# A change to a kernel

A Trainium2 kernel in raw Bass. Each change is traced through the code before it is run; then its result is given, and at the end why.

## The inputs

From the reference program:

~~~python
kernel_name = 'mk_seq_preln_d1_jaxref_r8_b6d8a0'
~~~

The reference program's inputs, by name, type and shape:

~~~text
L0_attn_x: float32 [16, 512, 128]
L0_attn_wq: float32 [128, 128]
L0_attn_wk: float32 [128, 128]
L0_attn_wv: float32 [128, 128]
L0_attn_wo: float32 [128, 128]
L0_ffn_wqkv: float32 [2, 128, 1536]
L0_ffn_q_scale: float32 [2, 64]
L0_ffn_k_scale: float32 [2, 64]
L0_ffn_wo: float32 [2, 512, 128]
L0_ffn_ln_g: float32 [2, 128]
L0_ffn_ln_b: float32 [2, 128]
L0_ffn_w1: float32 [2, 128, 682]
L0_ffn_b1: float32 [2, 682]
L0_ffn_w2: float32 [2, 341, 128]
L0_ffn_b2: float32 [2, 128]
~~~

## The kernel

This version passes the check below. Parts that the changes do not touch are left out, as marked.

~~~python
from contextlib import ExitStack
import numpy as np
import concourse.bass as bass
from concourse import mybir
ALU = mybir.AluOpType
ACT = mybir.ActivationFunctionType
AX = mybir.AxisListType
F32 = mybir.dt.float32
BF16 = mybir.dt.bfloat16
P = 128
B, S, D = 16, 512, 128
NT = S // P
LANES = 2
PAIRS = B // LANES
EPS = 1e-5
H1, E1 = 16, 8
VW = E1 + 1
SPLIT = 3
# ... lines 19 to 23 left out
L = 2
H2, E2, WIN = 8, 64, 64
INNER = H2 * E2
PAIR2 = H2 // 2
KEYS = WIN + P
UNITS = NT * PAIR2
HID = int(D * 4 * 2 / 3)
# ... lines 31 to 36 stand in the diff
        self.n, self.uses = n, uses
    def at(self, i, k=1, use=0):
        return i * (self.uses * self.n) + use * self.n + k
class Landed:
    def __init__(self, nc, ctx, name, n=1):
        self.sem = ctx.enter_context(nc.semaphore(name))
        self.n = n
    def before(self, i):
        return i * (16 * self.n)
    def now(self, i):
        return i * (16 * self.n) + 16 * self.n
class Chain:
    def __init__(self, nc, ctx, name, per_pair):
        self.sem = ctx.enter_context(nc.semaphore(name))
        self.per_pair, self.count = per_pair, 0
    def mark(self, ins):
        ins.then_inc(self.sem, 1)
        self.count += 1
        return self.count
    def wait(self, eng, i, mark):
        eng.wait_ge(self.sem, i * self.per_pair + mark)
    def link(self, eng, i, ins):
        self.wait(eng, i, self.mark(ins))
def build(nc, t, out):
    with ExitStack() as ctx:
        def sb(name, shape, dt=F32):
            return ctx.enter_context(nc.sbuf_tensor(name, shape, dt))
        def signal(name, n=1, uses=1):
            return Signal(nc, ctx, name, n, uses)
        def landed(name, n=1):
            return [Landed(nc, ctx, f"{name}{z}", n) for z in range(LANES)]
# ... lines 68 to 75 left out
        cos1 = sb("cos1", [P, S])
        sin1 = sb("sin1", [P, S])
        w1st = sb("w1st", [P, 6, P])
# ... lines 79 to 87 left out
        nhalf = sb("nhalf", [P, 2 * H2])
        X = [sb(f"X{z}", [P, NT, D]) for z in range(LANES)]
        Z = [sb(f"Z{z}", [P, NT, D]) for z in range(LANES)]
# ... lines 91 to 99 stand in the diff
        rec1 = [sb(f"rec1{z}", [P, NT, 4]) for z in range(LANES)]
# ... lines 101 to 106 stand in the diff
        QT = [sb(f"QT{z}", [P, 2, PAIR2, P]) for z in range(LANES)]
        VPB = [sb(f"VPB{z}", [P, 3, PAIR2, P]) for z in range(LANES)]
# ... lines 109 to 114 left out
        arr = [sb(f"arr{z}", [P, 8192]) for z in range(LANES)]
        QA = [a[:, 0:4096].bitcast(BF16).rearrange("p (h s) -> p h s", h=H1) for a in arr]
# ... lines 117 to 119 left out
        RS = [a[:, 2048:3072].rearrange("p (w c) -> p w c", w=2) for a in arr]
        QR = [a[:, 3072:4096].rearrange("p (w c) -> p w c", w=2) for a in arr]
        PR = [a[:, 4096:4864].rearrange("p (b h c) -> p b h c", b=2, h=2) for a in arr]
        PM = [a[:, 6144:6656].rearrange("p (b c) -> p b c", b=2) for a in arr]
# ... lines 124 to 137 stand in the diff
        parts_dram = [nc.dram_tensor(f"parts{z}", (2, SPLIT * E1, H1 * S), BF16, kind="Internal").ap()
                      for z in range(LANES)]
        consts = ctx.enter_context(nc.semaphore("consts"))
# ... lines 141 to 152 stand in the diff
        rope_sum = signal("rope_sum", n=2)
        part_hi = signal("part_hi", n=2)
        part_res = signal("part_res", n=2)
        part_mid = signal("part_mid", n=2)
        parts = signal("parts", n=2)
        stored = [landed("stored_q"), landed("stored_k")]
        laid = landed("laid", 2 * SPLIT + 1)
# ... lines 160 to 172 left out
        x1_ready = signal("x1_ready")
# ... lines 174 to 200 left out
        z_acc = signal("z_acc", n=NT, uses=L)
# ... lines 202 to 210 left out
        y_out = landed("y_out")
# ... lines 212 to 215 left out
        def _(sp):
# ... lines 217 to 227 left out
            ):
                sp.dma_start(dst, src).then_inc(consts, 16)
            for l in range(L):
                for c, (c0, w) in enumerate(CH):
                    sp.dma_start(w2[0:w, l, c, :], t["w2"][l, c0:c0 + w, :]).then_inc(consts, 16)
                sp.dma_start(rot[:, l, :, :, :], t["rot"]).then_inc(consts, 16)
# ... lines 234 to 253 stand in the diff
                                src = parts_dram[z][0, a * E1:(a + 1) * E1, :]
                                src = src.rearrange("(o p) c -> o p c", o=1).to_broadcast([SPLIT, E1, H1 * S])
                                dst = QA[z][r0:r0 + SPLIT * E1, :, :]
                            else:
                                src = parts_dram[z][1]
# ... lines 259 to 269 stand in the diff
                    sp.dma_start(out[batch].rearrange("(t p) d -> p t d", p=P),
                                 XN[z][:, :, :]).then_inc(y_out[z].sem, 16)
            for z in range(LANES):
                sp.wait_ge(y_out[z].sem, 1 + 16 * PAIRS)
        @block.tensor
        def _(pe):
            pe.wait_ge(consts, 16 * (N_CONST + L * 8))
            pe.wait_ge(made, N_MADE)
            def turn(dst, src, n=NT):
# ... lines 279 to 304 stand in the diff
                        for r in range(NT):
                            qt = NT - 1 - r
# ... lines 307 to 309 left out
                            last = pe.matmul(region[z][:, c0 + w - P:c0 + w], identb[:, :], causal[:, :],
                                             start=False, stop=True)
                        last.then_inc(scored.sem[z], 1)
                for z in range(LANES):
# ... lines 314 to 318 left out
                    last.then_inc(nm_tr.sem[z], 1)
# ... lines 320 to 341 left out
                for h in range(H1):
                    for z in range(LANES):
                        if h == 0:
                            pe.wait_ge(maxed.sem[z], maxed.at(i, H1))
                            pe.wait_ge(nm_laid[z].sem, nm_laid[z].now(i))
                        else:
                            pe.wait_ge(exped.sem[z], exped.at(i, h))
                        for kt in range(NT):
# ... lines 350 to 352 left out
                            last = pe.matmul(region[z][:, c0:c0 + P], identb[:, :], causal_t[:, :],
                                             start=False, stop=True)
                        last.then_inc(scored_t.sem[z], 1)
# ... lines 356 to 361 left out
                for z in range(LANES):
                    pe.wait_ge(mg_ready.sem[z], mg_ready.at(i, 4))
# ... lines 364 to 370 stand in the diff
                    last.then_inc(wo_done.sem[z], 1)
                def project_qk(l, tt):
                    for z in range(LANES):
# ... lines 374 to 378 left out
                        for n in range(2):
                            mm = pe.matmul(bank[z][n], ZT[z][:, tt * P:(tt + 1) * P],
                                           wqkv[:, l, n * INNER:(n + 1) * INNER], start=True, stop=True)
                        mm.then_inc(qk_done.sem[z], 1)
# ... lines 383 to 430 left out
                def attend(l, u):
                    tt, j = u // PAIR2, u % PAIR2
                    for z in range(LANES):
# ... lines 434 to 441 left out
                        if tt:
                            mm = pe.matmul(dst, VPB[z][:, (tt - 1) % 3, j, :], PT[z][:, u % 2, 2 * P:3 * P],
                                           start=False, stop=True)
                        mm.then_inc(pv2.sem[z], 1)
                def merge(l, tt):
                    for z in range(LANES):
                        pe.wait_ge(ot_ready.sem[z], ot_ready.at(i, PAIR2 * (tt + 1), l))
                        if tt + 2 < NT:
                            pe.wait_ge(rot_done.sem[z], rot_done.at(i, tt + 3, l))
                        for j in range(PAIR2):
                            mm = pe.matmul(bank[z][1][:, 0:D], OT[z][:, j, :], wo2[:, l, j, :],
                                           start=(j == 0), stop=(j == PAIR2 - 1))
                        mm.then_inc(wo2_done.sem[z], 1)
# ... lines 455 to 461 stand in the diff
                    project_qk(l, 0)
                    project_v(l, 0)
                    turn_q(l, 0)
                    turn_k(l, 0)
                    for tt in range(NT):
                        for k in range(PAIR2):
# ... lines 468 to 475 left out
                            if k == 2 and tt < NT - 1:
                                project_v(l, tt + 1)
# ... lines 478 to 489 stand in the diff
                        pe.matmul(bank[z][2][:, 0:NT * 64], shift[:, :], Z[z][:, :, 64:128], start=True, stop=True)
# ... lines 491 to 500 stand in the diff
                    for z in range(LANES):
                        for c, (c0, w) in enumerate(CH):
# ... lines 503 to 506 left out
                    for z in range(LANES):
                        pe.wait_ge(hid.sem[z], hid.at(i, 3, l))
                        for tt in range(NT):
                            for c, (c0, w) in enumerate(CH):
                                mm = pe.matmul(bank[z][3][:, tt * P:(tt + 1) * P], G[z][0:w, c, tt * P:(tt + 1) * P],
                                               w2[0:w, l, c, :], start=(c == 0), stop=(c == 2))
                        mm.then_inc(down_mm.sem[z], 1)
        @block.vector
        def _(v):
            v.wait_ge(consts, 16 * (N_CONST + L * 8))
            for l in range(L):
                for n in range(4):
                    m = v.tensor_tensor(rot[:, l, n, :, :], rot[:, l, n, :, :],
                                        scl[:, l, n:n + 1, :].to_broadcast([P, NT, E2]), ALU.mult)
            m.then_inc(tables, 1)
# ... lines 522 to 582 stand in the diff
                        for r in range(NT):
                            c0, w = SEG[r]
                            ins = v.tensor_reduce(nmax[z][:, NT - 1 - r, h:h + 1], region[z][:, c0:c0 + w], AX.X,
                                                  ALU.max, negate=True)
                        ins.then_inc(maxed.sem[z], 1)
                for z in range(LANES):
# ... lines 589 to 593 left out
                    v.tensor_tensor(nparts[z][:, :, 2 * H1:3 * H1], nres[z][:, :, :], nparts[z][:, :, 1 * H1:2 * H1],
                                    ALU.subtract).then_inc(nm_parts.sem[z], 1)
                for g in range(4):
                    for z in range(LANES):
# ... lines 598 to 600 left out
                        for half in range(2):
                            c = (2 * half + 2 * z) % 4
                            dst = MG[z][:, :, (4 * g + 2 * half) * E1:(4 * g + 2 * half + 2) * E1]
                            ins = v.tensor_tensor(dst.rearrange("p t (c e) -> p t c e", c=2),
                                                  heads[:, :, c:c + 2, 0:E1],
                                                  rec1[z][:, :, c:c + 2].unsqueeze(3).to_broadcast([P, NT, 2, E1]),
# ... lines 607 to 620 stand in the diff
                            v.wait_ge(qk_done.sem[z], qk_done.at(i, tt + 1, l))
# ... lines 622 to 629 left out
                        for s in range(2):
                            o, n = 32 * s, 32 * (1 - s)
                            ins = v.tensor_tensor(
                                ds[:, :, o:o + 32], src[:, :, n:n + 32],
                                rot[:, l, 2 * w + 1, tt:tt + 1, o:o + 32].to_broadcast([P, H2, 32]), ALU.mult)
                        ins.then_inc((rot_done if w else q_rot).sem[z], 1)
# ... lines 636 to 678 left out
                def add_heads(l, tt):
                    for z in range(LANES):
                        v.wait_ge(wo2_done.sem[z], wo2_done.at(i, tt + 1, l))
                        v.tensor_tensor(Z[z][:, tt, :], bank[z][1][:, 0:D], Z[z][:, tt, :],
                                        ALU.add).then_inc(z_acc.sem[z], 1)
                for l in range(L):
# ... lines 685 to 690 left out
                    for tt in range(NT):
                        for k in range(PAIR2):
# ... lines 693 to 702 left out
                            if tt >= 1 and k == 2:
# ... lines 704 to 716 stand in the diff
                            v.wait_ge(gelu.sem[z], gelu.at(i, c + 1, l))
                            v.scalar_tensor_tensor(out=G[z][0:w, c, :], in0=bank[z][c][0:w, :],
                                                   scalar=b1[0:w, l, 0, c:c + 1], in1=G[z][0:w, c, :],
                                                   op0=ALU.add, op1=ALU.mult).then_inc(hid.sem[z], 1)
                    for z in range(LANES):
                        v.wait_ge(down_mm.sem[z], down_mm.at(i, 1, l))
                        v.wait_ge(z_b2.sem[z], z_b2.at(i, 1, l))
                        zf = Z[z][:, :, :].rearrange("p t d -> p (t d)")
                        v.tensor_tensor(zf, bank[z][3], zf, ALU.add).then_inc(z_out.sem[z], 1)
# ... lines 726 to 754 stand in the diff
                def evacuate(g):
                    for z in range(LANES):
                        a.wait_ge(pv_done.sem[z], pv_done.at(i, 2 * g + 2))
                        a.copy(U[z], bank[z][3]).then_inc(u_ready.sem[z], 1)
                for h in range(H1):
# ... lines 760 to 764 left out
                                     scale=SCALE1).then_inc(exped.sem[z], 1)
# ... lines 766 to 772 stand in the diff
                        if tt:
# ... lines 774 to 777 left out
                def v_over(l, tt):
                    for z in range(LANES):
                        a.wait_ge(v_done.sem[z], v_done.at(i, tt + 1, l))
                        if tt > 1:
                            a.wait_ge(pv2.sem[z], pv2.at(i, (tt - 1) * PAIR2, l))
# ... lines 783 to 785 left out
                        a.copy(VPB[z][0:64, tt % 3, :, 0:64], last64[:, :, 0, :]).then_inc(v2_ready.sem[z], 1)
                def k_over(l, tt):
                    for z in range(LANES):
                        a.wait_ge(k_tr.sem[z], k_tr.at(i, tt + 1, l))
                        a.copy(KT[z][:, :, WIN + tt * P:WIN + (tt + 1) * P],
                               bank[z][0].rearrange("p (j q) -> p j q", j=PAIR2)).then_inc(kt_ready.sem[z], 1)
# ... lines 792 to 816 left out
                for l in range(L):
                    for z in range(LANES):
                        a.wait_ge(zt_tr.sem[z], zt_tr.at(i, 1, l))
                        a.copy(ZT[z][0:64, :], bank[z][0][0:64, :])
                        a.copy(ZT[z][64:128, 1:S], bank[z][0][64:128, 0:S - 1]).then_inc(zt_ready.sem[z], 1)
# ... lines 822 to 824 left out
                    for tt in range(NT):
                        for k in range(PAIR2):
# ... lines 827 to 832 left out
                            if tt < NT - 1:
                                if k == 0:
                                    squares(l, tt + 1)
                                if k == 2:
# ... lines 837 to 847 stand in the diff
                        for c, (c0, w) in enumerate(CH):
                            a.wait_ge(gate_mm.sem[z], gate_mm.at(i, c + 1, l))
                            a.activation(G[z][0:w, c, :], bank[z][1 + c][0:w, :], ACT.Gelu,
                                         bias=b1[0:w, l, 1, c:c + 1]).then_inc(gelu.sem[z], 1)
        @block.gpsimd
        def _(g):
            for z in range(LANES):
                g.memset(XN[z][:, 0, 0:1], 0.0).then_inc(y_out[z].sem, 1)
# ... lines 856 to 858 left out
                g.memset(QT[z][:, :, :, :], 0.0).then_inc(made, 1)
# ... lines 860 to 873 stand in the diff
                            g.wait_ge(q_rot.sem[z], q_rot.at(i, tt + 1, l))
                            if tt:
                                g.wait_ge(q_tr.sem[z], q_tr.at(i, tt, l))
                            g.tensor_tensor(QR[z][:, 0, :], RC[z][:, 0, :], RS[z][:, 0, :], ALU.add).then_inc(q_ready.sem[z], 1)
# ... lines 878 to 880 left out
                        for z in range(LANES):
                            g.wait_ge(ss_ready.sem[z], ss_ready.at(i, tt + 1, l))
                            if tt > 1:
                                g.wait_ge(exp2.sem[z], exp2.at(i, (tt - 1) * PAIR2, l))
                            g.tensor_tensor(inv[z][:, tt % 2, :], ss[z][:, :], nhalf[:, :], ALU.pow).then_inc(inv_ready.sem[z], 1)
# ... lines 886 to 888 left out
                            g.tensor_tensor(QR[z][:, 1, :].rearrange("p (h e) -> p h e", h=H2),
# ... lines 890 to 899 stand in the diff
    f = np.float32
    bf = mybir.dt.np(BF16)
    q, k = np.arange(P)[:, None], np.arange(P)[None, :]
# ... lines 903 to 928 left out
def kernel(**inputs):
# ... lines 930 to 936 left out
    swapped = np.roll(np.arange(E2), E2 // 2)
    b1 = np.zeros((P, L, 2, 3), a["f_b1"].dtype)
    for c, (c0, w) in enumerate(CH):
# ... lines 940 to 946 stand in the diff
        "lgb": np.stack([a["f_ln_g"].T, a["f_ln_b"].T], axis=2),
        "scl": np.stack([a["f_q_scale"], a["f_q_scale"][:, swapped], a["f_k_scale"], a["f_k_scale"][:, swapped]], axis=1),
# ... lines 949 to 957 left out
~~~

## The check

Each version is built for the chip and then run in the instruction-level simulator with its race detector on. The run must end, and the outputs must be finite and agree with the reference within bounds. A version can fail by a data race, a semaphore race, a deadlock, NaN or inf, wrong values, a read of memory that it has not written, or a refusal by the build. The simulator fills memory that was never written with NaN and refuses most reads of bytes that still belong to an earlier tile.

## Change 1, to the kernel above

~~~diff
--- before.py
+++ after.py
@@ -31,6 +31,11 @@
 CH = [(0, 128), (128, 128), (256, HID - 256)]
 NEG = -3.0e38
 DVE_ORDER = 174
+class Next:
+    def __init__(self, i):
+        self.i = i
+    def __mul__(self, n):
+        return self.i * n + n
 class Signal:
     def __init__(self, nc, ctx, name, n=1, uses=1):
         self.sem = [ctx.enter_context(nc.semaphore(f"{name}_{z}")) for z in range(LANES)]
@@ -91,9 +96,13 @@
         XN = [sb(f"XN{z}", [P, NT, D]) for z in range(LANES)]
         ZT = [sb(f"ZT{z}", [P, S]) for z in range(LANES)]
         stats = [sb(f"stats{z}", [P, NT, 12]) for z in range(LANES)]
+        stats_next = [sb(f"stats_next{z}", [P, NT, 12]) for z in range(LANES)]
         mv = [sb(f"mv{z}", [P, NT, 2]) for z in range(LANES)]
+        mv_next = [sb(f"mv_next{z}", [P, NT, 2]) for z in range(LANES)]
         veps = [sb(f"veps{z}", [P, NT]) for z in range(LANES)]
+        veps_next = [sb(f"veps_next{z}", [P, NT]) for z in range(LANES)]
         rstd = [sb(f"rstd{z}", [P, NT]) for z in range(LANES)]
+        rstd_next = [sb(f"rstd_next{z}", [P, NT]) for z in range(LANES)]
         nmax = [sb(f"nmax{z}", [P, NT, H1]) for z in range(LANES)]
         nres = [sb(f"nres{z}", [P, NT, H1]) for z in range(LANES)]
         nparts = [sb(f"nparts{z}", [P, NT, P], BF16) for z in range(LANES)]
@@ -101,6 +110,7 @@
         V1 = [sb(f"V1{z}", [P, NT, H1 * VW + 32 - VW]) for z in range(LANES)]
         mix = [sb(f"mix{z}", [P, 1536]) for z in range(LANES)]
         qkp = [m[:, :].bitcast(BF16).rearrange("p (w a s) -> p w a s", w=2, a=SPLIT) for m in mix]
+        X_next = [m[:, 0:512].rearrange("p (t d) -> p t d", t=NT) for m in mix]
         U = [m[:, 0:512] for m in mix]
         MG = [m[:, 512:1024].rearrange("p (t c) -> p t c", t=NT) for m in mix]
         NMT = [m[:, 1024:1280].bitcast(BF16) for m in mix]
@@ -124,14 +134,16 @@
         PP = [a[:, 6656:6912].rearrange("p (b c) -> p b c", b=2) for a in arr]
         PT = [a[:, 4864:5632].rearrange("p (b c) -> p b c", b=2) for a in arr]
         OT = [a[:, 5632:6144].rearrange("p (j q) -> p j q", j=PAIR2) for a in arr]
-        G = [a[:, 0:3 * S].rearrange("p (c s) -> p c s", c=3) for a in arr]
+        rope_t = [a[:, 0:1024].rearrange("p (w c) -> p w c", w=2) for a in arr]
+        rope_s = [a[:, 1024:2048].rearrange("p (w c) -> p w c", w=2) for a in arr]
         prob = [sb(f"prob{z}", [P, 4 * SCORES]) for z in range(LANES)]
         PT1 = [p[:, :].rearrange("p (b c) -> p b c", b=4) for p in prob]
         KT = [p[:, 0:PAIR2 * (WIN + S)].rearrange("p (j s) -> p j s", j=PAIR2) for p in prob]
         V2 = [p[:, 2304:3328].rearrange("p (b c) -> p b c", b=2) for p in prob]
         XT = [p[:, 4608:5120] for p in prob]
-        rope_s = [p[:, 0:1024].rearrange("p (w c) -> p w c", w=2) for p in prob]
-        rope_t = [p[:, 1024:2048].rearrange("p (w c) -> p w c", w=2) for p in prob]
+        G = [p[:, 2048:2048 + 3 * S].rearrange("p (c s) -> p c s", c=3) for p in prob]
+        XN_next = [p[:, 3584:4096].rearrange("p (t d) -> p t d", t=NT) for p in prob]
+        XT_next = [p[:, 4096:4608] for p in prob]
         ps = ctx.enter_context(nc.psum_tensor("ps", [P, 8, 512], F32))
         bank = [[ps[:, 4 * z + n, :] for n in range(4)] for z in range(LANES)]
         region = [ps[:, 4 * z:4 * z + 3, :].rearrange("p b c -> p (b c)") for z in range(LANES)]
@@ -141,12 +153,18 @@
         made = ctx.enter_context(nc.semaphore("made"))
         tables = ctx.enter_context(nc.semaphore("tables"))
         x_in = landed("x_in")
-        ln_var = signal("ln_var", uses=2 + L)
-        ln_rstd = signal("ln_rstd", uses=2 + L)
-        ln_out = signal("ln_out", uses=2 + L)
-        tr_done = signal("tr_done", uses=2 + L)
-        xt_ready = signal("xt_ready", uses=2 + L)
-        proj = signal("proj", n=4)
+        x_next_in = landed("x_next_in")
+        next_var = signal("next_var")
+        next_rstd = signal("next_rstd")
+        next_ln = signal("next_ln")
+        next_tr = signal("next_tr")
+        next_xt = signal("next_xt")
+        ln_var = signal("ln_var", uses=1 + L)
+        ln_rstd = signal("ln_rstd", uses=1 + L)
+        ln_out = signal("ln_out", uses=1 + L)
+        tr_done = signal("tr_done", uses=1 + L)
+        xt_ready = signal("xt_ready", uses=1 + L)
+        proj = signal("proj", n=2)
         v1_done = signal("v1_done")
         v1_ready = signal("v1_ready")
         roped = signal("roped", n=2)
@@ -234,20 +252,19 @@
                 for n in range(4):
                     sp.dma_start(scl[:, l, n, :],
                                  t["scl"][l:l + 1, n, :].to_broadcast([P, E2])).then_inc(consts, 16)
-            with sp.Fori(0, PAIRS) as i:
-                row = [sp.snap(i * LANES + z) for z in range(LANES)]
-                for z in range(LANES):
-                    batch = row[z]
-                    sp.dma_start(X[z][:, :, :],
-                                 t["x"][batch].rearrange("(t p) d -> p t d", p=P)).then_inc(x_in[z].sem, 16)
+            def load_next(batches):
+                for z in range(LANES):
+                    sp.dma_start(X_next[z], t["x"][batches[z]].rearrange("(t p) d -> p t d", p=P)).then_inc(
+                        x_next_in[z].sem, 16)
+            def lay_out(n):
                 for z in range(LANES):
                     for w in range(2):
-                        sp.wait_ge(parts.sem[z], parts.at(i, w + 1))
+                        sp.wait_ge(parts.sem[z], parts.at(n, w + 1))
                         sp.dma_start(parts_dram[z][w].rearrange("(a p) (h s) -> (p h) a s", a=SPLIT, h=H1),
                                      qkp[z][:, w, :, :]).then_inc(stored[w][z].sem, 16)
                 for z in range(LANES):
                     for w in range(2):
-                        sp.wait_ge(stored[w][z].sem, stored[w][z].now(i))
+                        sp.wait_ge(stored[w][z].sem, stored[w][z].now(n))
                         for a in range(SPLIT):
                             r0 = a * SPLIT * E1
                             if w == 0:
@@ -259,11 +276,22 @@
                                 dst = KA[z][r0:r0 + SPLIT * E1, :, :]
                             sp.dma_start(dst, src).then_inc(laid[z].sem, 16)
                     sp.dma_start(KA[z][QK_ROWS:ROWS, :, :], t["ones"]).then_inc(laid[z].sem, 16)
+            load_next(list(range(LANES)))
+            lay_out(0)
+            with sp.Fori(0, PAIRS) as i:
+                row = [sp.snap(i * LANES + z) for z in range(2 * LANES)]
+                for z in range(LANES):
+                    sp.dma_start(X[z][:, :, :],
+                                 t["x"][row[z]].rearrange("(t p) d -> p t d", p=P)).then_inc(x_in[z].sem, 16)
                 for z in range(LANES):
                     sp.wait_ge(nmt_ready.sem[z], nmt_ready.at(i, 1))
                     for a in range(SPLIT):
                         sp.dma_start(QA[z][QK_ROWS + a:QK_ROWS + a + 1, :, :],
                                      NMT[z][a * H1:(a + 1) * H1, :]).then_inc(nm_laid[z].sem, 16)
+                for z in range(LANES):
+                    sp.wait_ge(x1_ready.sem[z], x1_ready.at(i, 1))
+                load_next(row[LANES:])
+                lay_out(Next(i))
                 for z in range(LANES):
                     batch = row[z]
                     sp.wait_ge(fin.sem[z], fin.at(i, 1))
@@ -279,26 +307,35 @@
                 for tt in range(n):
                     last = pe.transpose(dst[:, tt * P:(tt + 1) * P], src(tt), ident[:, :])
                 return last
+            def next_turn(n):
+                for z in range(LANES):
+                    pe.wait_ge(next_ln.sem[z], next_ln.at(n, 1))
+                    turn(bank[z][0], lambda tt: XN_next[z][:, tt, :]).then_inc(next_tr.sem[z], 1)
+            def next_project(n, w):
+                for z in range(LANES):
+                    if w:
+                        pe.wait_ge(roped.sem[z], roped.at(n, 1))
+                    else:
+                        pe.wait_ge(next_xt.sem[z], next_xt.at(n, 1))
+                    for m in range(2):
+                        mm = pe.matmul(bank[z][m], w1st[:, 2 * w + m, :], XT_next[z], start=True, stop=True)
+                    mm.then_inc(proj.sem[z], 1)
+            def next_values(n):
+                for z in range(LANES):
+                    pe.wait_ge(roped.sem[z], roped.at(n, 2))
+                    for tt in range(NT):
+                        mm = pe.matmul(bank[z][0][:, tt * P:(tt + 1) * P], XT_next[z][:, tt * P:(tt + 1) * P],
+                                       w1st[:, 4, :], start=True, stop=True)
+                    mm.then_inc(v1_done.sem[z], 1)
+            next_turn(0)
+            next_project(0, 0)
+            next_project(0, 1)
+            next_values(0)
             with pe.Fori(0, PAIRS) as i:
-                for z in range(LANES):
-                    pe.wait_ge(ln_out.sem[z], ln_out.at(i, 1, 0))
-                    turn(bank[z][3], lambda tt: XN[z][:, tt, :]).then_inc(tr_done.sem[z], 1)
-                for z in range(LANES):
-                    pe.wait_ge(xt_ready.sem[z], xt_ready.at(i, 1, 0))
-                    for n in range(4):
-                        pe.matmul(bank[z][n], w1st[:, n, :], XT[z], start=True,
-                                  stop=True).then_inc(proj.sem[z], 1)
-                for z in range(LANES):
-                    pe.wait_ge(roped.sem[z], roped.at(i, 1))
-                    for tt in range(NT):
-                        last = pe.matmul(bank[z][0][:, tt * P:(tt + 1) * P], XT[z][:, tt * P:(tt + 1) * P],
-                                         w1st[:, 4, :], start=True, stop=True)
-                    last.then_inc(v1_done.sem[z], 1)
                 for h in range(H1):
                     for z in range(LANES):
                         if h == 0:
                             pe.wait_ge(v1_ready.sem[z], v1_ready.at(i, 1))
-                            pe.wait_ge(roped.sem[z], roped.at(i, 2))
                             pe.wait_ge(laid[z].sem, laid[z].now(i))
                         else:
                             pe.wait_ge(maxed.sem[z], maxed.at(i, h))
@@ -364,7 +401,7 @@
                     pe.wait_ge(exped.sem[z], exped.at(i, H1))
                     turn(bank[z][0], lambda tt: MG[z][:, tt, :]).then_inc(tr_done.sem[z], 1)
                 for z in range(LANES):
-                    pe.wait_ge(xt_ready.sem[z], xt_ready.at(i, 1, 1))
+                    pe.wait_ge(xt_ready.sem[z], xt_ready.at(i, 1, 0))
                     for tt in range(NT):
                         last = pe.matmul(bank[z][1][:, tt * P:(tt + 1) * P], XT[z][:, tt * P:(tt + 1) * P],
                                          w1st[:, 5, :], start=True, stop=True)
@@ -455,7 +492,7 @@
                 for l in range(L):
                     for z in range(LANES):
                         if l == 0:
-                            pe.wait_ge(ln_out.sem[z], ln_out.at(i, 1, 1))
+                            pe.wait_ge(ln_out.sem[z], ln_out.at(i, 1, 0))
                         else:
                             pe.wait_ge(z_out.sem[z], z_out.at(i, 1, l - 1))
                         turn(bank[z][0], lambda tt: Z[z][:, tt, :]).then_inc(zt_tr.sem[z], 1)
@@ -478,12 +515,26 @@
                             if u >= 2:
                                 attend(l, u - 2)
                             if k == 2 and tt >= 1:
+                                if l == L - 1 and tt == NT - 1:
+                                    for z in range(LANES):
+                                        pe.wait_ge(roped.sem[z], roped.at(Next(i), 1))
                                 merge(l, tt - 1)
                             if k == 3 and tt < NT - 1:
                                 turn_k(l, tt + 1)
+                            if l == L - 1 and tt == NT - 1:
+                                if k == 0:
+                                    next_turn(Next(i))
+                                if k == 1:
+                                    next_project(Next(i), 0)
+                                if k == 3:
+                                    for z in range(LANES):
+                                        pe.wait_ge(z_acc.sem[z], z_acc.at(i, NT - 1, l))
+                                    next_project(Next(i), 1)
                     turn_p(l, UNITS - 1)
                     attend(l, UNITS - 2)
                     attend(l, UNITS - 1)
+                    if l == L - 1:
+                        next_values(Next(i))
                     merge(l, NT - 1)
                     for z in range(LANES):
                         pe.wait_ge(z_acc.sem[z], z_acc.at(i, NT, l))
@@ -491,10 +542,12 @@
                         pe.matmul(bank[z][2][:, 64:NT * 64], corner[:, :], Z[z][:, 0:NT - 1, 64:128], start=False,
                                   stop=True, skip_group_check=True).then_inc(shifted.sem[z], 1)
                     for z in range(LANES):
-                        pe.wait_ge(ln_out.sem[z], ln_out.at(i, 1, 2 + l))
+                        pe.wait_ge(ln_out.sem[z], ln_out.at(i, 1, 1 + l))
+                        if l == L - 1:
+                            pe.wait_ge(v1_ready.sem[z], v1_ready.at(Next(i), 1))
                         turn(bank[z][0], lambda tt: XN[z][:, tt, :]).then_inc(tr_done.sem[z], 1)
                     for z in range(LANES):
-                        pe.wait_ge(xt_ready.sem[z], xt_ready.at(i, 1, 2 + l))
+                        pe.wait_ge(xt_ready.sem[z], xt_ready.at(i, 1, 1 + l))
                         for c, (c0, w) in enumerate(CH):
                             pe.matmul(bank[z][1 + c][0:w, :], w1[:, l, HID + c0:HID + c0 + w], XT[z],
                                       start=True, stop=True).then_inc(gate_mm.sem[z], 1)
@@ -522,61 +575,73 @@
             v.wait_ge(tables, 1)
             v.wait_ge(made, N_MADE)
             chain = Chain(nc, ctx, "dve_order", DVE_ORDER)
+            this = (stats, mv, veps, rstd), ln_var, ln_rstd, ln_out
+            following = (stats_next, mv_next, veps_next, rstd_next), next_var, next_rstd, next_ln
+            def moments(i, pieces, which):
+                (stats, mv, veps, _), var, _, _ = which
+                counted = []
+                for z in range(LANES):
+                    for tt in range(NT):
+                        n = len(pieces(z, tt))
+                        for m, piece in enumerate(pieces(z, tt)):
+                            if z == 1 and tt == NT - 1 and m == n - 1:
+                                chain.wait(v, i, counted[0])
+                            ins = v.bn_stats(stats[z][:, tt, 6 * m:6 * m + 6], piece)
+                    counted.append(chain.mark(ins))
+                for z in range(LANES):
+                    for tt in range(NT):
+                        ins = v.bn_aggr(mv[z][:, tt, :], stats[z][:, tt, 0:6 * n])
+                    chain.link(v, i, ins)
+                    if z == 0:
+                        chain.wait(v, i, counted[1])
+                    v.tensor_scalar(veps[z][:, :], mv[z][:, :, 1], EPS, None, ALU.add).then_inc(var.sem[z], 1)
+            def normalise(n, z, dst, pieces, which, use=0):
+                (_, mv, _, rstd), _, root, done = which
+                v.wait_ge(root.sem[z], root.at(n, 1, use))
+                for tt in range(NT):
+                    c = 0
+                    for piece in pieces(z, tt):
+                        w = piece.shape[-1]
+                        ins = v.tensor_scalar(dst[z][:, tt, c:c + w], piece, mv[z][:, tt, 0:1],
+                                              rstd[z][:, tt:tt + 1], ALU.subtract, ALU.mult)
+                        c += w
+                ins.then_inc(done.sem[z], 1)
+            next_x = lambda z, tt: [X_next[z][:, tt, :]]
+            def next_moments(n, i):
+                for z in range(LANES):
+                    v.wait_ge(x_next_in[z].sem, x_next_in[z].now(n))
+                moments(i, next_x, following)
+            def next_normalise(n):
+                for z in range(LANES):
+                    normalise(n, z, XN_next, next_x, following)
+            def next_rope(n, w):
+                for z in range(LANES):
+                    v.wait_ge(proj.sem[z], proj.at(n, w + 1))
+                    v.tensor_tensor(rope_t[z][:, w, :], bank[z][0], cos1[:, :], ALU.mult)
+                    v.tensor_tensor(rope_s[z][:, w, :], bank[z][1], sin1[:, :],
+                                    ALU.mult).then_inc(roped.sem[z], 1)
+            def next_sum(n, w):
+                for z in range(LANES):
+                    v.wait_ge(roped.sem[z], roped.at(n, w + 1))
+                    v.tensor_tensor(rope_t[z][:, w, :], rope_t[z][:, w, :], rope_s[z][:, w, :],
+                                    ALU.add).then_inc(rope_sum.sem[z], 1)
+            def next_rest(n, w):
+                for z in range(LANES):
+                    v.wait_ge(part_hi.sem[z], part_hi.at(n, w + 1))
+                    v.tensor_tensor(rope_s[z][:, w, :], rope_t[z][:, w, :], qkp[z][:, w, 0, :],
+                                    ALU.subtract).then_inc(part_res.sem[z], 1)
+            def next_low(n, w):
+                for z in range(LANES):
+                    v.wait_ge(part_mid.sem[z], part_mid.at(n, w + 1))
+                    v.tensor_tensor(qkp[z][:, w, 2, :], rope_s[z][:, w, :], qkp[z][:, w, 1, :],
+                                    ALU.subtract).then_inc(parts.sem[z], 1)
+            next_moments(0, 0)
+            next_normalise(0)
+            for step in (next_rope, next_sum, next_rest, next_low):
+                for w in range(2):
+                    step(0, w)
+            before_loop = chain.count
             with v.Fori(0, PAIRS) as i:
-                def moments(pieces):
-                    counted = []
-                    for z in range(LANES):
-                        for tt in range(NT):
-                            n = len(pieces(z, tt))
-                            for m, piece in enumerate(pieces(z, tt)):
-                                if z == 1 and tt == NT - 1 and m == n - 1:
-                                    chain.wait(v, i, counted[0])
-                                ins = v.bn_stats(stats[z][:, tt, 6 * m:6 * m + 6], piece)
-                        counted.append(chain.mark(ins))
-                    for z in range(LANES):
-                        for tt in range(NT):
-                            ins = v.bn_aggr(mv[z][:, tt, :], stats[z][:, tt, 0:6 * n])
-                        chain.link(v, i, ins)
-                        if z == 0:
-                            chain.wait(v, i, counted[1])
-                        v.tensor_scalar(veps[z][:, :], mv[z][:, :, 1], EPS, None, ALU.add).then_inc(ln_var.sem[z], 1)
-                def normalise(z, dst, pieces, use):
-                    v.wait_ge(ln_rstd.sem[z], ln_rstd.at(i, 1, use))
-                    for tt in range(NT):
-                        c = 0
-                        for piece in pieces(z, tt):
-                            w = piece.shape[-1]
-                            ins = v.tensor_scalar(dst[z][:, tt, c:c + w], piece, mv[z][:, tt, 0:1],
-                                                  rstd[z][:, tt:tt + 1], ALU.subtract, ALU.mult)
-                            c += w
-                    ins.then_inc(ln_out.sem[z], 1)
-                for z in range(LANES):
-                    v.wait_ge(x_in[z].sem, x_in[z].now(i))
-                moments(lambda z, tt: [X[z][:, tt, :]])
-                for z in range(LANES):
-                    v.wait_ge(y_out[z].sem, 1 + y_out[z].before(i))
-                    normalise(z, XN, lambda z, tt: [X[z][:, tt, :]], 0)
-                for z in range(LANES):
-                    for w in range(2):
-                        v.wait_ge(proj.sem[z], proj.at(i, 2 * w + 2))
-                        v.tensor_tensor(rope_t[z][:, w, :], bank[z][2 * w], cos1[:, :], ALU.mult)
-                        v.tensor_tensor(rope_s[z][:, w, :], bank[z][2 * w + 1], sin1[:, :],
-                                        ALU.mult).then_inc(roped.sem[z], 1)
-                for z in range(LANES):
-                    for w in range(2):
-                        v.wait_ge(roped.sem[z], roped.at(i, w + 1))
-                        v.tensor_tensor(rope_t[z][:, w, :], rope_t[z][:, w, :], rope_s[z][:, w, :],
-                                        ALU.add).then_inc(rope_sum.sem[z], 1)
-                for z in range(LANES):
-                    for w in range(2):
-                        v.wait_ge(part_hi.sem[z], part_hi.at(i, w + 1))
-                        v.tensor_tensor(rope_s[z][:, w, :], rope_t[z][:, w, :], qkp[z][:, w, 0, :],
-                                        ALU.subtract).then_inc(part_res.sem[z], 1)
-                for z in range(LANES):
-                    for w in range(2):
-                        v.wait_ge(part_mid.sem[z], part_mid.at(i, w + 1))
-                        v.tensor_tensor(qkp[z][:, w, 2, :], rope_s[z][:, w, :], qkp[z][:, w, 1, :],
-                                        ALU.subtract).then_inc(parts.sem[z], 1)
                 for h in range(H1):
                     for z in range(LANES):
                         v.wait_ge(scored.sem[z], scored.at(i, h + 1))
@@ -607,14 +672,15 @@
                                                   ALU.mult)
                         ins.then_inc(mg_ready.sem[z], 1)
                 for z in range(LANES):
+                    v.wait_ge(x_in[z].sem, x_in[z].now(i))
                     v.wait_ge(wo_done.sem[z], wo_done.at(i, 1))
                     v.tensor_tensor(X[z][:, :, :].rearrange("p t d -> p (t d)"), bank[z][1],
                                     X[z][:, :, :].rearrange("p t d -> p (t d)"), ALU.add).then_inc(x1_ready.sem[z], 1)
                 for z in range(LANES):
                     v.wait_ge(x1_ready.sem[z], x1_ready.at(i, 1))
-                moments(lambda z, tt: [X[z][:, tt, :]])
-                for z in range(LANES):
-                    normalise(z, Z, lambda z, tt: [X[z][:, tt, :]], 1)
+                moments(i, lambda z, tt: [X[z][:, tt, :]], this)
+                for z in range(LANES):
+                    normalise(i, z, Z, lambda z, tt: [X[z][:, tt, :]], this, 0)
                 def rotate(l, tt, w):
                     for z in range(LANES):
                         if w == 0:
@@ -704,13 +770,35 @@
                                 add_heads(l, tt - 1)
                             if tt < NT - 1 and k == 3:
                                 q_over(l, tt + 1)
+                            if l == L - 1:
+                                if u == UNITS - PAIR2 - 1:
+                                    next_moments(Next(i), i)
+                                if u == UNITS - PAIR2:
+                                    next_normalise(Next(i))
+                                if u == UNITS - 3:
+                                    next_rope(Next(i), 0)
+                                if u == UNITS - 2:
+                                    next_sum(Next(i), 0)
+                                if u == UNITS - 1:
+                                    next_rope(Next(i), 1)
+                                    next_rest(Next(i), 0)
+                    if l == L - 1:
+                        next_low(Next(i), 0)
                     add_heads(l, NT - 1)
+                    halves = lambda z, tt: [Z[z][:, tt, 0:64], bank[z][2][:, tt * 64:(tt + 1) * 64]]
+                    if l == L - 1:
+                        next_sum(Next(i), 1)
                     for z in range(LANES):
                         v.wait_ge(shifted.sem[z], shifted.at(i, 1, l))
-                    halves = lambda z, tt: [Z[z][:, tt, 0:64], bank[z][2][:, tt * 64:(tt + 1) * 64]]
-                    moments(halves)
-                    for z in range(LANES):
-                        normalise(z, XN, halves, 2 + l)
+                    moments(i, halves, this)
+                    if l == L - 1:
+                        next_rest(Next(i), 1)
+                    for z in range(LANES):
+                        if l == 0:
+                            v.wait_ge(y_out[z].sem, 1 + y_out[z].before(i))
+                        normalise(i, z, XN, halves, this, 1 + l)
+                    if l == L - 1:
+                        next_low(Next(i), 1)
                     for z in range(LANES):
                         for c, (c0, w) in enumerate(CH):
                             v.wait_ge(up_mm.sem[z], up_mm.at(i, c + 1, l))
@@ -726,29 +814,35 @@
                 for z in range(LANES):
                     v.wait_ge(z_out.sem[z], z_out.at(i, 1, L - 1))
                     v.tensor_tensor(XN[z][:, :, :], X[z][:, :, :], Z[z][:, :, :], ALU.add).then_inc(fin.sem[z], 1)
-            assert chain.count == DVE_ORDER, chain.count
+            assert chain.count - before_loop == DVE_ORDER, chain.count - before_loop
         @block.scalar
         def _(a):
             a.wait_ge(consts, 16 * (N_CONST + L * 8))
             a.wait_ge(made, N_MADE)
-            with a.Fori(0, PAIRS) as i:
-                def to_xt(use, src_bank):
-                    for z in range(LANES):
-                        a.wait_ge(tr_done.sem[z], tr_done.at(i, 1, use))
-                        a.copy(XT[z], bank[z][src_bank]).then_inc(xt_ready.sem[z], 1)
-                to_xt(0, 3)
-                for z in range(LANES):
-                    a.wait_ge(v1_done.sem[z], v1_done.at(i, 1))
+            def next_x_over(n):
+                for z in range(LANES):
+                    a.wait_ge(next_tr.sem[z], next_tr.at(n, 1))
+                    a.copy(XT_next[z], bank[z][0]).then_inc(next_xt.sem[z], 1)
+            def next_high(n, w):
+                for z in range(LANES):
+                    a.wait_ge(rope_sum.sem[z], rope_sum.at(n, w + 1))
+                    a.copy(qkp[z][:, w, 0, :], rope_t[z][:, w, :]).then_inc(part_hi.sem[z], 1)
+            def next_middle(n, w):
+                for z in range(LANES):
+                    a.wait_ge(part_res.sem[z], part_res.at(n, w + 1))
+                    a.copy(qkp[z][:, w, 1, :], rope_s[z][:, w, :]).then_inc(part_mid.sem[z], 1)
+            def next_v_over(n):
+                for z in range(LANES):
+                    a.wait_ge(v1_done.sem[z], v1_done.at(n, 1))
                     a.copy(V1[z][:, :, 0:H1 * VW].rearrange("p t (h e) -> p t h e", h=H1)[:, :, :, 0:E1],
                            bank[z][0].rearrange("p (t h e) -> p t h e", t=NT, h=H1)).then_inc(v1_ready.sem[z], 1)
-                for z in range(LANES):
-                    for w in range(2):
-                        a.wait_ge(rope_sum.sem[z], rope_sum.at(i, w + 1))
-                        a.copy(qkp[z][:, w, 0, :], rope_t[z][:, w, :]).then_inc(part_hi.sem[z], 1)
-                for z in range(LANES):
-                    for w in range(2):
-                        a.wait_ge(part_res.sem[z], part_res.at(i, w + 1))
-                        a.copy(qkp[z][:, w, 1, :], rope_s[z][:, w, :]).then_inc(part_mid.sem[z], 1)
+            next_x_over(0)
+            next_high(0, 0)
+            next_high(0, 1)
+            next_middle(0, 0)
+            next_middle(0, 1)
+            next_v_over(0)
+            with a.Fori(0, PAIRS) as i:
                 for z in range(LANES):
                     a.wait_ge(nm_tr.sem[z], nm_tr.at(i, 1))
                     a.copy(NMT[z], bank[z][3][:, 0:256].bitcast(BF16)).then_inc(nmt_ready.sem[z], 1)
@@ -766,7 +860,9 @@
                     if h % 4 == 0 and h >= 4:
                         evacuate(h // 4 - 1)
                 evacuate(3)
-                to_xt(1, 0)
+                for z in range(LANES):
+                    a.wait_ge(tr_done.sem[z], tr_done.at(i, 1, 0))
+                    a.copy(XT[z], bank[z][0]).then_inc(xt_ready.sem[z], 1)
                 def squares(l, tt):
                     for z in range(LANES):
                         a.wait_ge(qk_done.sem[z], qk_done.at(i, tt + 1, l))
@@ -837,11 +933,22 @@
                                     v_over(l, tt + 1)
                                 if k == 3:
                                     k_over(l, tt + 1)
+                            elif l == L - 1:
+                                if k == 0:
+                                    next_x_over(Next(i))
+                                if k == 2:
+                                    next_high(Next(i), 0)
+                                if k == 3:
+                                    next_middle(Next(i), 0)
                     p_over(l, UNITS - 1)
                     o_over(l, UNITS - 2)
                     o_over(l, UNITS - 1)
-                    for z in range(LANES):
-                        a.wait_ge(tr_done.sem[z], tr_done.at(i, 1, 2 + l))
+                    if l == L - 1:
+                        next_v_over(Next(i))
+                        next_high(Next(i), 1)
+                        next_middle(Next(i), 1)
+                    for z in range(LANES):
+                        a.wait_ge(tr_done.sem[z], tr_done.at(i, 1, 1 + l))
                         a.activation(XT[z], bank[z][0], ACT.Identity, scale=lgb[:, l, 0:1],
                                      bias=lgb[:, l, 1:2]).then_inc(xt_ready.sem[z], 1)
                     for z in range(LANES):
@@ -860,14 +967,18 @@
                 g.memset(VPB[z][:, :, :, :], 0.0).then_inc(made, 1)
             g.memset(nhalf[:, :], -0.5).then_inc(made, 1)
             g.wait_ge(made, N_MADE)
+            def next_root(n):
+                for z in range(LANES):
+                    g.wait_ge(next_var.sem[z], next_var.at(n, 1))
+                    g.tensor_tensor(rstd_next[z][:, :], veps_next[z][:, :], nhalf[:, 0:NT],
+                                    ALU.pow).then_inc(next_rstd.sem[z], 1)
+            next_root(0)
             with g.Fori(0, PAIRS) as i:
                 def root(z, use):
                     g.wait_ge(ln_var.sem[z], ln_var.at(i, 1, use))
                     g.tensor_tensor(rstd[z][:, :], veps[z][:, :], nhalf[:, 0:NT], ALU.pow).then_inc(ln_rstd.sem[z], 1)
                 for z in range(LANES):
                     root(z, 0)
-                for z in range(LANES):
-                    root(z, 1)
                 for l in range(L):
                     for tt in range(NT):
                         for z in range(LANES):
@@ -890,10 +1001,12 @@
                                             RC[z][:, 1, :].rearrange("p (h e) -> p h e", h=H2),
                                             inv[z][:, tt % 2, H2:2 * H2].unsqueeze(2).to_broadcast([P, H2, E2]),
                                             ALU.mult).then_inc(k_ready.sem[z], 1)
-                    for z in range(LANES):
-                        root(z, 2 + l)
-                    for z in range(LANES):
-                        g.wait_ge(ln_out.sem[z], ln_out.at(i, 1, 2 + l))
+                    if l == L - 1:
+                        next_root(Next(i))
+                    for z in range(LANES):
+                        root(z, 1 + l)
+                    for z in range(LANES):
+                        g.wait_ge(ln_out.sem[z], ln_out.at(i, 1, 1 + l))
                         g.tensor_tensor(Z[z][:, :, :], Z[z][:, :, :], b2[:, l:l + 1, :].to_broadcast([P, NT, D]),
                                         ALU.add).then_inc(z_b2.sem[z], 1)
 def constants():
@@ -940,7 +1053,7 @@
         for s in range(2):
             b1[0:w, :, s, c] = a["f_b1"][:, s * HID + c0:s * HID + c0 + w].T
     arrays = {
-        "x": a["a_x"],
+        "x": np.concatenate([a["a_x"], a["a_x"][:LANES]]),
         "w1st": np.stack([by_width(a["a_wq"], same), by_width(a["a_wq"], turned), by_width(a["a_wk"], same),
                           by_width(a["a_wk"], turned), a["a_wv"].T, a["a_wo"].T], axis=1),
         "wqkv": a["f_wqkv"], "wo2": a["f_wo"], "w1": a["f_w1"], "w2": a["f_w2"], "b1": b1, "b2": a["f_b2"],
~~~

### Trace

1. Hunks in order.
- `Next`: `__mul__` gives `self.i * n + n`.
- New buffers `stats_next`, `mv_next`, `veps_next`, `rstd_next`; `X_next` in `mix` 0:512.
- `rope_t`/`rope_s` move to `arr` 0:2048, `G` to `prob` 2048:3584; `XN_next` is `prob` 3584:4096, `XT_next` 4096:4608.
- Semaphores `x_next_in`, `next_*`; `uses` goes from 2+L to 1+L; `proj` n from 4 to 2.
- SP: `load_next`, `lay_out`, a prologue and a tail per pair.
- PE: prologue; next pair's work in the last layer on banks 0 and 1; waits renumbered.
- Vector: `moments`/`normalise` take a set; next-pair steps from u=11; `y_out` wait moved to l==0.
- Scalar and GpSimd: matching pieces.
- Host: `x` gains two batches.

2. Index arithmetic. `Signal.at` begins with `i * (self.uses * self.n)`, so `Next(i)` yields (i+1)*uses*n+k; `Landed.now` starts with a product too. `x_next_in`: prologue gives 16, waited by `now(0)`=16; pair 0's load gives 32, waited by `now(Next(0))`=16+16=32; at i=7 the wait is 144, nine loads. `proj.at(n, w + 1)` gets one increment per `next_project`: pair 0 has 1 and 2, pair 1 has 3 and 4. These agree.

3. Does `DVE_ORDER` still hold? One `moments` call marks four times. The loop had four calls (x, x1, two `halves`) and has four now (x1, two `halves`, next). So 174 stays. The prologue adds 4 marks, the first loop mark is numbered 5, and at pair i its count is 4+174i+1 = 174i+5, as `chain.wait` computes. The assert subtracts `before_loop`.

4. Renumbered uses. `ln_rstd`, `ln_out`, `tr_done`, `xt_ready` have use 0 (x1 or MG), then 1+l: three increments each per pair. GpSimd calls `root(z, 0)` and `root(z, 1 + l)`; PE waits 0 and 1+l; Scalar waits `tr_done` 0 and 1+l. All match.

5. `mix`. `X_next` covers `U`. SP waits `x1_ready`, which follows `wo_done`, MG's transpose and `mg_ready` 4, so the printed U work is over. `qkp` w=0 part 0 overlaps X_next: Scalar writes it after `rope_sum`, and that chain goes back through `proj`, `next_xt`, `next_tr` to `next_ln`, the increment of the last X_next reader. The earlier store read of qkp ended at SP's own `stored` wait. Next pair's `U` comes after `laid`, hence after `stored`. Ordered throughout.

6. `arr`: can QA's DMA (0:4096) overwrite `rope_s` w=1 while it is used? In `lay_out` the first loop waits `parts` 1 and 2 for both lanes before any destination DMA. `parts` 2 comes from `next_low(…,1)`, the last reader of `rope_s` w=1. KA's 4096:8192 covers PT and OT; that same `next_low` is issued after the `shifted` wait, which PE gives after every `attend` and `merge`. Moving `G` out of `arr` is needed here, since nothing orders gelu against these DMAs.

7. Does the rope at u=13 hit older data in 0:2048? `RC` is defined in left-out lines. Its tt=3 readers on GpSimd give `q_ready`/`k_ready`; PE issues `turn_k(l, 3)` at tt=2, k=3, before `next_project`. The waits inside `turn_k` are not printed.

8. `prob`. `G` overlaps KT from 2048 and V2. Gelu waits `gate_mm`, after all attends on PE, whose matmuls complete in program order, as the Trainium skill's TensorE page says. Layer 1 rewrites KT after `z_out`, hence after `down_mm`. `PT1` of the next pair covers G, XN_next and XT_next; its exp waits on `scored_t`, issued after `down_mm` and `next_values`. No overlap in time.

9. Banks 0 and 1. At u=12 `next_turn` writes bank 0, last read by `k_over(3)`. PE's scores for tt=3 need that KT; the `kt_ready` wait is in left-out lines. At u=13 `next_project(0)` writes banks 0 and 1: bank 0 was read by the `next_xt` copy, bank 1 by `q_over(l, 3)`, earlier on Vector than `next_ln`; the skill calls that queue strict FIFO. At u=14 `merge(2)` waits `roped` 1 before bank 1. At u=15 the second project waits `z_acc` 3 and `roped` 1. `next_values` waits `roped` 2, `merge(3)` follows; the XN transpose waits `v1_ready`. Each reuse has its wait.

10. `project_qk` occupies banks 0 and 1 whole, so unit work running beside it should lie in 2 and 3; the destinations in `attend` and the scores are not printed.

11. Cycle hunt for pair i, last layer. Vector u=12 waits `next_rstd`; GpSimd reaches `next_root` after tt=3, already needed by `turn_k(3)`. PE u=12 waits `next_ln`; Vector u=13 waits `proj` 1 from PE u=13. PE u=14 waits `roped` 1, then merges; Vector u=14 adds heads, then sums; Scalar u=14 copies high. PE u=15 waits `z_acc` 3; Vector u=15 ropes w=1, then rests w=0, which needs Scalar u=14. Scalar u=15 waits `part_res` 1, and Vector waits `part_mid` 1 only after the loop.

12. Continuing: PE's `attend(15)` needs `p_over(15)`, after Scalar's middle copy; that is available. `next_values` and `merge(3)` follow, then `add_heads(3)`, `next_sum(1)`; Scalar's `next_high(1)` waits on that sum, Vector's `next_rest(1)` on `part_hi` 2, Scalar's `next_middle(1)` on `part_res` 2, Vector's `next_low(1)` on `part_mid` 2. PE's gelu work lies beyond. No cycle in the printed lines. The prologue has the same acyclic order.

13. Removed waits. PE's h=0 dropped `roped` 2; `laid` implies `parts`, hence the rope. Region banks 0 to 2 of the next pair: PE waited `hid` 3 earlier, and hid reads them after gelu. Bank 3, read by `z_out`, is next written by `nm_tr` after Vector's later maxima. The X load of pair i+1 follows SP's `fin` wait; the new `x_in` wait precedes the X add. XN's first write of a pair is now at l==0, where the `y_out` wait stands.

14. Last trip: rows 16 and 17 are read from the extended `x`, copies of batches 0 and 1, so values are finite and within bounds if `t["x"]` takes its shape from `arrays` (left out). The last `laid` DMAs are never awaited, and nothing touches `arr` afterwards.

15. The sizes of the new tensors sum to 2*(192+32+16+16)=512 bytes per partition, and there are 12 more semaphores; totals cannot be formed from the print. Operands are of kinds already used: bn_stats on SBUF, pow on GpSimd in SBUF, bank copies on Scalar.

16. Weighing: no printed line gives a fault. The riskiest new access is QA's early DMA over the rope buffers, closed by `sp.wait_ge(parts.sem[z], parts.at(n, w + 1))` for both w before any layout. Remaining risk is a bank order in unseen lines, or space. The forecast is a pass.

Verdict before the run: it passes the check (chance of passing: 82 in 100).

### Result

The version failed with a semaphore race.

~~~text
SemaphoreRace: The program ends on core 0 but no engine of the core is ordered after these semaphore increments. Wait for each on core 0 before the program ends (a plain Pool drain also waits for Pool's own DMAs):
  semaphore $149 laid0: SP (I-173) (incremented it to 912), SP (I-174) (incremented it to 928), SP (I-175) (incremented it to 944), 3 more, and last SP (I-180) (incremented it to 1008)
  semaphore $150 laid1: SP (I-182) (incremented it to 912), SP (I-183) (incremented it to 928), SP (I-184) (incremented it to 944), 3 more, and last SP (I-189) (incremented it to 1008)
~~~

## Trying a fix

Step 14 found the unwaited DMAs but called them harmless. With `lay_out(0)` before the loop, `lay_out(Next(i))` makes nine layouts of seven DMAs per lane; the ninth raises `laid0` and `laid1` from 896 to 1008. PE's last `laid` wait stops at 896. SP must wait for 1008 before ending.

~~~diff
--- before.py
+++ after.py
@@ -300,4 +300,5 @@
             for z in range(LANES):
                 sp.wait_ge(y_out[z].sem, 1 + 16 * PAIRS)
+                sp.wait_ge(laid[z].sem, laid[z].now(PAIRS))
         @block.tensor
         def _(pe):
~~~

`laid[z].now(PAIRS)` is 8 * 112 + 112 = 1008, the exact final count on each lane, so SP ends after all the increments that the message lists. Every one of those DMAs is issued before the wait, so it cannot deadlock. The other next-pair semaphores already have a wait for their last count. The remaining risk is a wrong value in the output comparison, which the end-of-program error may have hidden. Chance of passing: 92 in 100.

The patched version passed the check.

The pass confirms that a wait for 1008 on each lane clears the report and that the outputs agree; the patched version was not run on a chip. It cures the fault: SP now really waits for the ninth layout's DMAs. No overlap between pairs is given up. "SP must wait" is too strong: the message asks for any engine, so PE could wait after its loop.

## Why change 1 failed

The message gives the rule: some engine must be ordered after each of these DMA increments before the program ends. Before the change each layout preceded PE's `laid` wait in its own pair, so eight layouts met eight waits. The ninth prepares an unused pair. Whether its late landing harms a chip was not run; the Trainium skill's DMA page says a DMA semaphore must be 0 at first use, so an increment that lands after the program ends could matter to later work.

The trace in hindsight. Step 14 reached the fact and dropped it: "The last `laid` DMAs are never awaited, and nothing touches `arr` afterwards." It treated the missing wait as a question of memory only, and left out whether an increment may stay without a waiter at the program's end.

Step 2 ran the arithmetic for `x_next_in` over nine loads and found the closing wait of 144. It did not do the same for `laid`.

The printed code showed the contrast beforehand. SP's tail ends with `sp.wait_ge(y_out[z].sem, 1 + 16 * PAIRS)`, a wait that drains the output DMAs, and in the failing version it has no counterpart for `laid`. The other ninth-round DMAs do have a waiter: `stored` inside `lay_out`, `x_next_in` in `next_moments(Next(i), i)`. Of these DMA semaphores, `laid` alone has its consumer in the following trip, which does not exist after i = 7. Step 16 then weighed none of this, and its claim that "no printed line gives a fault" is false: the ninth layout and PE's last `laid` wait are both printed.

To carry over. When a change prefetches the next trip's work inside a loop, compare the final value of each semaphore that this work raises with the largest value any engine waits for. If no engine is ordered after the extra last round's DMA increments, add a wait before the program ends, even if nobody uses its data.
